# A change to a kernel

A Trainium2 kernel in Tile. Each change is traced through the code before it is run; then its result is given, and at the end why.

## The inputs

The reference program's inputs, by name, type and shape:

~~~text
x: float32 [625, 768]
src: int32 [20625]
dst: int32 [20625]
L0_gnn_W: float32 [768, 768]
L0_gnn_b: float32 [768]
L0_ffn_norm1_w: float32 [768]
L0_ffn_norm3_w: float32 [768]
L0_ffn_gate_w: float32 [8, 768]
L0_ffn_w1: float32 [8, 1024, 768]
L0_ffn_b1: float32 [8, 1024]
L0_ffn_w2: float32 [8, 768, 1024]
L0_ffn_b2: float32 [8, 768]
L0_ffn_w3: float32 [8, 1024, 768]
L0_ffn_b3: float32 [8, 1024]
L0_ffn_fc1_w: float32 [2048, 768]
L0_ffn_fc1_b: float32 [2048]
L0_ffn_fc2_w: float32 [768, 2048]
L0_ffn_fc2_b: float32 [768]
L1_gnn_W_fc: float32 [64, 64]
L1_gnn_attn_l: float32 [12, 64]
L1_gnn_attn_r: float32 [12, 64]
L1_gnn_W_res: float32 [64, 64]
L1_ffn_norm_w: float32 [768]
L1_ffn_router_w: float32 [8, 768]
L1_ffn_gate_w: float32 [8, 1536, 768]
L1_ffn_up_w: float32 [8, 1536, 768]
L1_ffn_down_w: float32 [8, 768, 1536]
~~~

## The kernel

This version passes the check below. Parts that the changes do not touch are left out, as marked.

~~~python
import numpy as np
import concourse.bass as bass
import concourse.tile as tile
from concourse import mybir
from concourse.bass import ds
from concourse.masks import make_identity
F32 = mybir.dt.float32
F16 = mybir.dt.float16
BF16 = mybir.dt.bfloat16
I32 = mybir.dt.int32
U32 = mybir.dt.uint32
AF = mybir.ActivationFunctionType
OP = mybir.AluOpType
AX = mybir.AxisListType
PSUM = bass.MemoryType.PSUM
ENG = mybir.EngineType
P = 128
N = 625
T = 5
NT = T * P
D = 768
C6 = D // P
HF = D // 2
H = 12
DH = 64
NE = 8
EDGES = 20625
ECH = 164
EPN = EDGES // N
WN = 25
NW = N // WN
SLACK = 8
WS = 256.0
IWS = 1.0 / WS
# ... lines 35 to 39 left out
ROWS = NT + P
NF = {"0": 8, "1": 12}
AHEAD = 5
AGB = 4
FAF = 1
LOADS = 6
MAN = 1
GM = 1
S0 = 2
S1 = 3
S2 = 2
# ... lines 51 to 56 stand in the diff
    for r, cap in enumerate(caps):
        out.append([(o, min(P, cap - o)) for o in range(0, cap, P)])
    return out
class Kern:
    def __init__(self, tc, A, caps=None, slack=SLACK):
        self.tc, self.nc, self.A = tc, tc.nc, A
        self.caps = list(caps or CAPS)
        self.bases = [sum(self.caps[:r]) for r in range(NE)]
# ... lines 65 to 72 left out
    def bcast(self, ap, shape, axis):
        for a in sorted(axis if isinstance(axis, (list, tuple)) else [axis]):
            ap = ap.unsqueeze(a)
        return ap.to_broadcast(shape)
    def rsqrt(self, pool, v, n):
        ops, y = self.rsqrt_ops(pool, v, n)
        for f in ops:
            f()
        return y
    def rsqrt_ops(self, pool, v, n, out=None):
        y = pool.tile([P, n], F32, name="rq") if out is None else out
        return [lambda: self.nc.gpsimd.tensor_tensor(y, v, self.half[:, :n], op=OP.pow)], y
    def stats(self, pool, x, mv):
        nc = self.nc
        st = pool.tile([P, 2, 6], F32, name="bn")
        for i in range(2):
            nc.vector.bn_stats(st[:, i, :], x[:, i * HF:(i + 1) * HF])
        nc.vector.bn_aggr(mv, st)
    def split_w(self, st, h, l):
        nc = self.nc
        nc.scalar.activation(h, st, AF.Copy, scale=WS)
        nc.vector.scalar_tensor_tensor(l, st, WS, h, op0=OP.mult, op1=OP.subtract)
    def to_T(self, ps, tag, x, t, th, tl, bufs=2):
        nc = self.nc
        for g in range(2):
            pt = ps.tile([P, 512], F32, name=tag, bufs=bufs)
            for c in range(3):
                k = 3 * g + c
                nc.tensor.transpose(pt[:, c * P:(c + 1) * P], x[:, k * P:(k + 1) * P], self.idf)
            v = pt[:, :3 * P].rearrange("p (c n) -> p c n", c=3)
            hh = th[:, 3 * g:3 * g + 3, t * P:(t + 1) * P]
            nc.scalar.activation(hh, v, AF.Copy)
            nc.vector.tensor_tensor(tl[:, 3 * g:3 * g + 3, t * P:(t + 1) * P], v, hh, op=OP.subtract)
# ... lines 106 to 115 left out
        self.half = pool.tile([P, 2 * T], F32, name="half")
        nc.gpsimd.memset(self.half, -0.5)
        self.idf = pool.tile([P, P], F32, name="idf")
# ... lines 119 to 133 left out
        self.ones_f = pool.tile([P, P], F32, name="ones_f")
# ... lines 135 to 140 left out
        nc.vector.tensor_scalar(self.dummy, self.pidx, float(NT), None, op0=OP.add)
# ... lines 142 to 153 left out
    def gnn0(self, gb):
        tc, nc, A = self.tc, self.nc, self.A
        X = self.X
        with tc.tile_pool(name="g0", bufs=1, reuse_waits="tile") as g0, \
                tc.tile_pool(name="g0s", bufs=2, reuse_waits="tile") as sm, \
                tc.tile_pool(name="g0p", bufs=2, space=PSUM, reuse_waits="tile") as ps:
# ... lines 160 to 165 left out
                w = self.wst.tile([P, 2 * D], F32, name="wst")
# ... lines 167 to 169 left out
            key = g0.tile([P, ECH], F32, name="key")
            low = g0.tile([P, ECH], F16, name="low")
            q_i = g0.tile([P, 2, ECH], I32, name="q_i")
            xTh = g0.tile([P, C6, NT], F16, name="xTh")
            xTl = g0.tile([P, C6, NT], F16, name="xTl")
# ... lines 175 to 183 left out
            mv = g0.tile([P, T, 2], F32, name="mv")
            ve = g0.tile([P, T], F32, name="ve")
# ... lines 186 to 195 left out
                st["nm"] = nm = sm.tile([P, T], F32, name="nm")
# ... lines 197 to 200 left out
                st["xl", t] = xl = sm.tile([P, D], F32, name="xl")
# ... lines 202 to 204 left out
            def drops(k):
                for _ in range(min(k, len(drip))):
                    drip.pop(0)()
            def flip(t):
                xl = st.pop(("xl", t))
                for g in range(2):
                    st["fp", t, g] = pt = ps.tile([P, 512], F32, name="tp")
                    for c in range(3):
                        k = 3 * g + c
                        nc.tensor.transpose(pt[:, c * P:(c + 1) * P], xl[:, k * P:(k + 1) * P], self.idf)
                    nc.scalar.activation(xTh[:, 3 * g:3 * g + 3, t * P:(t + 1) * P],
                                         pt[:, :3 * P].rearrange("p (c n) -> p c n", c=3), AF.Copy)
# ... lines 217 to 236 left out
            def turn(w, lost=False):
                pt = ps.tile([P, 512], F32, name="tp")
                nc.tensor.transpose(pt[:, :P], Cw[:, w, :], self.idf)
                src = pt[:, :WN * T].rearrange("p (d q) -> p q d", q=T)
                ws = slice(w * WN, (w + 1) * WN)
                nc.scalar.activation(CTh[:, :, ws], src, AF.Copy)
                if lost:
                    nc.vector.tensor_tensor(CTl[:, :, ws], src, CTh[:, :, ws], op=OP.subtract)
# ... lines 245 to 379 left out
    def attention(self, xfT, gather):
        tc, nc, A = self.tc, self.nc, self.A
        X = self.X
        xTh, xTl = xfT
        w1n = self.row("norm1", 1)
        w3n = self.row("norm3", 2)
        with tc.tile_pool(name="at", bufs=1, reuse_waits="tile") as at, \
                tc.tile_pool(name="ats", bufs=2, side="right", reuse_waits="tile") as sm, \
                tc.tile_pool(name="atp", bufs=2, space=PSUM, reuse_waits="tile") as ps:
# ... lines 389 to 395 left out
            def moments(t):
                mv = sm.tile([P, 2], F32, name="mv")
                self.stats(sm, X[:, t, :], mv)
                ve = sm.tile([P, 2], F32, name="ve")
                nc.gpsimd.tensor_scalar(ve[:, 0:1], mv[:, 1:2], 1e-5, None, op0=OP.add)
                nc.gpsimd.tensor_scalar(ve[:, 1:2], mv[:, 1:2], 8.0 * (1.0 + 1e-5), 8.0 * 1e-10,
                                        op0=OP.mult, op1=OP.add)
                sh = self.cp.tile([P, 2, 2], F32, name=f"sh{t}")
                self.rsqrt_ops(sm, ve, 2, sh[:, 1, :])[0][0]()
                nc.gpsimd.tensor_scalar(sh[:, 0, :], sh[:, 1, :], mv[:, 0:1], -1.0, op0=OP.mult, op1=OP.mult)
                shifts.append(sh)
# ... lines 407 to 418 left out
                        pt = ps.tile([P, 4, 2 * P], F16, name="pt", bufs=3)
# ... lines 420 to 442 left out
            def drops(k):
                for _ in range(min(k, len(drip))):
                    drip.pop(0)()
# ... lines 446 to 452 left out
                nm = sm.tile([P, 1], F32, name="nm", bufs=4)
# ... lines 454 to 462 left out
            def flip(i):
                pr = pr3[:, i % 3, :]
                PTh = sm.tile([P, T, P], F16, name="PTh", bufs=3)
                PTl = sm.tile([P, T, P], F16, name="PTl", bufs=3)
                for lo, m in ((0, 3), (3, 2)):
                    drops(1)
                    pt = ps.tile([P, 4, P], F32, name="pt", bufs=3)
                    for j in range(m):
                        nc.tensor.transpose(pt[:, j, :], pr[:, (lo + j) * P:(lo + j + 1) * P], self.idf)
                    nc.scalar.activation(PTh[:, lo:lo + m, :], pt[:, :m, :], AF.Copy)
                    nc.vector.tensor_tensor(PTl[:, lo:lo + m, :], pt[:, :m, :], PTh[:, lo:lo + m, :],
                                            op=OP.subtract)
                st["pt", i] = PTh, PTl
# ... lines 476 to 487 left out
                    rd = sm.tile([P, 4], F32, name="rd", bufs=3)
# ... lines 489 to 513 left out
                junk = sm.tile([P, D], F32, name="junk", bufs=1)
# ... lines 515 to 523 left out
            def finish(t):
                st["xf", t] = xf = sm.tile([P, D], F32, name="xf")
                r = st["r", t][:, 0:1]
                if t < T - 1:
                    nc.gpsimd.tensor_scalar(xf, XL[:, t, :], r, None, op0=OP.mult)
                    nc.gpsimd.tensor_tensor(xf, xf, w3n, op=OP.mult)
                else:
                    nc.vector.scalar_tensor_tensor(xf, XL[:, t, :], r, w3n, op0=OP.mult, op1=OP.mult)
                nc.gpsimd.dma_start(self.xf_d[t * P:(t + 1) * P, :], xf)
                nc.gpsimd.tensor_tensor(X[:, t, :], X[:, t, :], XL[:, t, :], op=OP.add)
            def turn(t):
                self.to_T(ps, "pt", st.pop(("xf", t)), t, xTh, xTl, 3)
# ... lines 536 to 554 left out
        xf = sm.tile([P, D], F32, name="xf")
# ... lines 556 to 559 left out
        tc, nc, A = self.tc, self.nc, self.A
        xTh, xTl = xfT
        R = {}
        big = self.rt
        def tl(shape, dt=F32, name="x"):
            return big.tile(shape, dt, name="rt_" + name)
        gst = tl([P, C6, NE], F32, "gst")
        nc.sync.dma_start(gst, A["gate_" + key])
        gw = tl([P, C6, 2, NE], F16, "gw")
# ... lines 569 to 571 left out
        pl = ps.tile([P, T, 2, NE], F32, name="xt", bufs=8 - AGB)
# ... lines 573 to 580 left out
        nc.vector.tensor_reduce(mx, lg, axis=AX.X, op=OP.max)
        nc.vector.tensor_tensor(lg, lg, self.bcast(mx, [P, T, NE], 2), op=OP.subtract)
# ... lines 583 to 585 left out
        nc.vector.tensor_reduce(sm_, pe, axis=AX.X, op=OP.add)
        nc.vector.reciprocal(sm_, sm_)
        nc.vector.tensor_tensor(pe, pe, self.bcast(sm_, [P, T, NE], 2), op=OP.mult)
        top = tl([P, T, NE], F32, "top")
# ... lines 590 to 605 left out
        sel = tl([P, T, NE], F16, "sel")
        nc.vector.tensor_tensor(sel, oh[:, 0], oh[:, 1], op=OP.add)
        pp = ps.tile([P, T + 1, NE], F32, name="xt", bufs=8 - AGB)
# ... lines 609 to 614 left out
        cnt = pos[:, T, :]
# ... lines 616 to 621 left out
        nc.vector.tensor_reduce(rank, cube, axis=AX.X, op=OP.add)
# ... lines 623 to 633 left out
        nc.vector.tensor_reduce(order, cube2, axis=AX.X, op=OP.add)
# ... lines 635 to 639 left out
        nc.vector.tensor_tensor(ov, cnt, capE, op=OP.subtract)
# ... lines 641 to 644 left out
        nc.vector.tensor_reduce(nblk, steps, axis=AX.X, op=OP.add)
        nc.vector.tensor_tensor(cube, self.lt8, self.bcast(nblk, [P, NE, NE], 1), op=OP.mult)
        ovb = tl([P, NE], F32, "ovb")
        nc.vector.tensor_reduce(ovb, cube, axis=AX.X, op=OP.add)
        ovt = tl([P, 1], F32, "ovt")
        nc.vector.tensor_reduce(ovt, nblk, axis=AX.X, op=OP.add)
# ... lines 651 to 654 left out
        nc.vector.tensor_scalar(diff, ovb, float(P), OVF0, op0=OP.mult, op1=OP.add)
# ... lines 656 to 660 left out
        nc.vector.tensor_tensor(ge, ge, self.bcast(diff, [P, T, NE], 1), op=OP.mult)
# ... lines 662 to 686 left out
        pi = ps.tile([P, self.nb, 6], F32, name="xt", bufs=8 - AGB)
# ... lines 688 to 710 left out
        ws = tl([P, nb], F32, "ws" + suf)
# ... lines 712 to 724 left out
        nc, ps = self.nc, self.eps
        xh = self.xp.tile([P, C6, max(self.caps)], F16, name="xh")
        xl = self.xp.tile([P, C6, max(self.caps)], F16, name="xl")
        for ((o, n), b), xg in zip(zip(blocks, ids), xgs):
            for g in range(2):
                pt = ps.tile([P, 3, P], F32, name="xt", bufs=8 - AGB)
# ... lines 731 to 738 left out
        wst, whl = self.wpools[self.wi % len(self.wpools)]
        self.wi += 1
        st = wst.tile([P, 2 * D], F32, name="wst")
        h = whl.tile([P, 2 * D], F16, name="wh")
        l = whl.tile([P, 2 * D], F16, name="wl")
# ... lines 744 to 747 left out
        A, nf = self.A, NF[key]
# ... lines 749 to 769 left out
            self.st_[j] = st = self.wpools[j % len(self.wpools)][0].tile([P, 2 * D], F32, name="wst")
# ... lines 771 to 779 left out
            self.wl_[j] = l = self.wpools[j % len(self.wpools)][1].tile([P, 2 * D], F16, name="wl")
# ... lines 781 to 787 left out
    def stage1(self, key, bt, x, cap, after=None):
        nc, A, ps = self.nc, self.A, self.eps
        xh, xl = x
# ... lines 791 to 832 left out
    def stage2(self, key, h, cap):
        nc, A, ps = self.nc, self.A, self.eps
# ... lines 835 to 837 left out
        for d in range(C6):
# ... lines 839 to 848 left out
            else:
                nc.scalar.activation(yT[:, d, :cap], py[:, 0, :cap], AF.Identity, scale=IWS,
                                     bias=bt[:, 16 + d:17 + d])
# ... lines 852 to 854 left out
    def put_y(self, R, suf, yT, blocks, ids):
        nc, ps = self.nc, self.eps
        for (o, n), b in zip(blocks, ids):
            yr = self.ex.tile([P, D], F32, name="yr", bufs=3)
            for g in range(2):
                pt = ps.tile([P, 3, P], F32, name="xt", bufs=8 - AGB)
                for c in range(3):
                    nc.tensor.transpose(pt[:n, c, :], yT[:, 3 * g + c, o:o + n], self.idf)
                nc.scalar.activation(yr[:n, g * HF:(g + 1) * HF], pt[:n, :, :].rearrange("p c n -> p (c n)"),
                                     AF.Copy, scale=R["ws" + suf][:n, b:b + 1])
# ... lines 865 to 871 stand in the diff
                               skip_runtime_bounds_check_because="ranks are a permutation of the experts")
                for r in range(NE)]
        bl, bi = self.blocks, self.block_ids
        msch = tc.manual_schedule()
        if MAN:
            msch.__enter__()
        bt = self.biases(key, regs[ORDER[0]])
        self.begin([c for r in ORDER for c in self.chunks(key, regs[r])])
        r = ORDER[0]
        x = self.x_of(self.gather(R, "", bl[r], bi[r]), bl[r], bi[r])
        yT = None
        for i, r in enumerate(ORDER):
            q = ORDER[i + 1] if i + 1 < NE else None
            gs = self.gather(R, "", bl[q], bi[q]) if q is not None else None
            def put(o=ORDER[i - 1], i=i, yT=yT):
                if i:
                    self.put_y(R, "", yT, bl[o], bi[o])
            h = self.stage1(key, bt, x, self.caps[r], put)
# ... lines 890 to 895 stand in the diff
        if MAN:
            msch.__exit__(None, None, None)
        big = self.rt
        def tl(shape, dt=F32, name="x"):
            return big.tile(shape, dt, name="rt_" + name)
        ctr = tl([P, 1], F32, "ctr")
        nc.vector.memset(ctr, 0.0)
        n_ov = nc.values_load(R["ovt_i"][0:1, 0:1], min_val=0, max_val=24,
                              skip_runtime_bounds_check_because="a count of blocks of tokens")
        with tc.For_i(0, n_ov, 1) as _:
            a = tl([P, NE], F32, "oa")
            nc.vector.tensor_tensor(a, ctr.to_broadcast([P, NE]), R["ovb"], op=OP.is_ge)
            b = tl([P, NE], F32, "ob")
            nc.vector.tensor_tensor(b, R["ovb"], R["nblk"], op=OP.add)
# ... lines 910 to 923 left out
            for k in range(2):
                for t in range(T):
                    nc.vector.tensor_scalar(so[:, k, t, :], self.iota[:, :P], rel[:, k, t:t + 1], None,
                                            op0=OP.is_equal)
            pi = self.eps.tile([P, 1, 6], F32, name="xt", bufs=8 - AGB)
            for i, (k, t) in enumerate([(k, t) for k in range(2) for t in range(T)]):
                nc.tensor.matmul(pi[:, 0, :], so[:, k, t, :], R["info"][:, k, t, :], start=i == 0, stop=i == 2 * T - 1)
            self.slot_info(tl, R, pi, 1, "o")
            self.begin(self.chunks(key, e))
            xo = self.x_of(self.gather(R, "o", [(0, P)], [0]), [(0, P)], [0])
            ho = self.stage1(key, self.biases(key, e), xo, P)
            yo = self.stage2(key, ho, P)
            self.put_y(R, "o", yo, [(0, P)], [0])
            nc.vector.tensor_scalar(ctr, ctr, 1.0, None, op0=OP.add)
    def shared(self, sm, xfT, acc_d):
        tc, nc, A, ps = self.tc, self.nc, self.A, self.eps
        X = self.X
        xTh, xTl = xfT
        with tc.tile_pool(name="sh", bufs=1, reuse_waits="tile") as sh, tc.tile_pool(name="shs", bufs=2) as ss:
            fb = sh.tile([P, 16], F32, name="fb")
            nc.sync.dma_start(fb, A["fc1_b"])
            b2 = self.row("fc2_b", 3)
            F2h = sh.tile([P, 16, D], F16, name="F2h")
            F2l = sh.tile([P, 16, D], F16, name="F2l")
            zh = sh.tile([P, 16, NT], F16, name="zh")
            zl = sh.tile([P, 16, NT], F16, name="zl")
            half = NT // 2
            for f2 in range(8):
                wh, wl = self.weights(A["fc1"][f2], 2 * D)
# ... lines 953 to 970 left out
                st = self.wst.tile([P, 2 * D], F32, name="wst")
# ... lines 972 to 974 left out
            for t in range(T):
# ... lines 976 to 986 left out
                for g in range(2):
                    hs = slice(g * HF, (g + 1) * HF)
# ... lines 989 to 991 left out
    def layer0(self, stop):
        tc, nc = self.tc, self.nc
        acc_d = tc.dram_tile([ROWS, D], F32, name="acc_d")
        self.xf_d = tc.dram_tile([NT, D], F32, name="xf0_d")
        with tc.tile_pool(name="xfT", bufs=1, side="right", reuse_waits="tile") as xp:
            xTh = xp.tile([P, C6, NT], F16, name="xTh")
            xTl = xp.tile([P, C6, NT], F16, name="xTl")
            with tc.tile_pool(name="g0b", bufs=1, side="right", reuse_waits="tile") as gb:
                gather = self.gnn0(gb)
                nc.gpsimd.dma_start(self.C_d[N:, :], self.zz[:NT - N, :NT])
                nc.gpsimd.dma_start(acc_d[NT:, :], self.zz)
                if stop == "gnn0":
                    with tc.tile_pool(name="gp", bufs=2, space=PSUM) as ps:
                        for t in range(T):
                            gather(t, ps.tile([P, 2, 512], F32, name="s"))
# ... lines 1007 to 1026 stand in the diff
    def dump_tok(self, name, X):
# ... lines 1028 to 1236 stand in the diff
        with tc.tile_pool(name="xfT1", bufs=1, reuse_waits="tile") as xp:
# ... lines 1238 to 1243 stand in the diff
                    tc.tile_pool(name="ps1", bufs=2, space=PSUM, reuse_waits="tile") as self.eps, \
                    tc.tile_pool(name="wst1", bufs=3, reuse_waits="tile") as ws, \
                    tc.tile_pool(name="whl1", bufs=6, reuse_waits="tile") as wl:
                R = self.route("1", None, (xTh, xTl), self.eps)
                self.wpools = [(self.wst, wl), (ws, wl)]
                self.experts("1", R, A["out"])
    def body(self, stop=None):
        tc, nc = self.tc, self.nc
        with tc.tile_pool(name="const", bufs=1, reuse_waits="tile") as cp, \
                tc.tile_pool(name="rows", bufs=2, reuse_waits="tile") as self.rows, \
                tc.tile_pool(name="wst", bufs=3, reuse_waits="tile") as self.wst:
            self.wi, self.cp = 0, cp
            self.consts(cp)
            self.X = cp.tile([P, T, D], F32, name="X")
            self.C_d = tc.dram_tile([NT, NT], F32, name="C_d")
# ... lines 1259 to 1282 left out
    for key, a, b, d in (("0", "L0_ffn_w1", "L0_ffn_w3", "L0_ffn_w2"),
                         ("1", "L1_ffn_gate_w", "L1_ffn_up_w", "L1_ffn_down_w")):
# ... lines 1285 to 1303 left out
    A = {n: nc.dram_tensor(n, a.shape, mybir.dt.from_np(a.dtype), kind="ExternalInput").ap()
         for n, a in arrays.items()}
# ... lines 1306 to 1310 left out
~~~

## The check

Each version is built for the chip and then run in the instruction-level simulator with its race detector on. The run must end, and the outputs must be finite and agree with the reference within bounds. A version can fail by a data race, a semaphore race, a deadlock, NaN or inf, wrong values, a read of memory that it has not written, or a refusal by the build. The simulator fills memory that was never written with NaN and refuses most reads of bytes that still belong to an earlier tile. Tile gives a tile its slot at its first write; tiles of one tag take their slots in the order in which the code first writes them, while other ready work may be reordered; a deadlock over slots is found when the kernel is built. The race detector takes semaphore waits and drains, with what follows from them, as order. Queue order serves between TensorE's matmuls and transposes, except in the row-tile case below; on another engine it does not order a compute instruction's write after an earlier compute instruction's read, whatever the distance. It also counts as data races, when nothing orders them, two engines on one PSUM bank and 32-partition quadrant, reads included; two matmuls from different row tiles of one tiling mode into one bank and quadrant; and two Pool instructions in which different Q7 cores both read or both write the same 16 partitions, the cores being counted from each operand's start partition. A wait on an engine's compute instruction covers its earlier compute instructions. Most reads of SBUF or PSUM bytes last written under another tensor's name are refused, padding included.

## Change 1, to the kernel above

~~~diff
--- before.py
+++ after.py
@@ -51,6 +51,11 @@
 S3 = 1
 S4 = 6
 S5 = 20
+GA = 2
+GB = 1
+GC = 3
+GS = 2
+GF = (3, 4, 6, 5)
 ORDER = [0, 6, 1, 5, 2, 4, 3, 7]
 def blocks_of(caps):
     out = []
@@ -865,7 +870,7 @@
             nc.gpsimd.indirect_dma_start(
                 out=self.acc_d, out_offset=bass.IndirectOffsetOnAxis(ap=R["si" + suf][:n, b:b + 1], axis=0),
                 in_=yr[:n, :], in_offset=None, compute_op=OP.add)
-    def experts(self, key, R, acc_d):
+    def experts(self, key, R, acc_d, between=None):
         tc, nc, A = self.tc, self.nc, self.A
         self.acc_d = acc_d
         regs = [nc.values_load(R["order_i"][0:1, r:r + 1], engines=[ENG.SP], min_val=0, max_val=NE - 1,
@@ -890,6 +895,8 @@
             if q is not None:
                 bt = self.biases(key, regs[q])
                 x = self.x_of(gs, bl[q], bi[q])
+            if between is not None:
+                between(i)
             yT = self.stage2(key, h, self.caps[r])
         r = ORDER[-1]
         self.put_y(R, "", yT, bl[r], bi[r])
@@ -1007,20 +1014,31 @@
                     self.dump_tok("x1", self.X)
                     return
                 self.attention((xTh, xTl), gather)
-            with tc.tile_pool(name="whl", bufs=3, reuse_waits="tile") as whl, \
-                    tc.tile_pool(name="rt0", bufs=1, reuse_waits="tile") as self.rt, \
-                    tc.tile_pool(name="xp0", bufs=2, reuse_waits="tile") as self.xp, \
-                    tc.tile_pool(name="ps0", bufs=2, space=PSUM, reuse_waits="tile") as self.eps:
-                self.wpools = [(self.wst, whl)]
-                R = self.route("0", None, (xTh, xTl), self.eps)
-                self.shared(None, (xTh, xTl), acc_d)
-                with tc.tile_pool(name="ex0", bufs=2, reuse_waits="tile") as self.ex, \
-                        tc.tile_pool(name="wst0", bufs=3, reuse_waits="tile") as ws, \
-                        tc.tile_pool(name="whl0", bufs=3, reuse_waits="tile") as wl:
-                    self.wpools.append((ws, wl))
-                    self.experts("0", R, acc_d)
+            whl_, rt_, xp_, ps_ = (tc.tile_pool(name="whl", bufs=3, reuse_waits="tile"),
+                                   tc.tile_pool(name="rt0", bufs=1, reuse_waits="tile"),
+                                   tc.tile_pool(name="xp0", bufs=2, reuse_waits="tile"),
+                                   tc.tile_pool(name="ps0", bufs=2, space=PSUM, reuse_waits="tile"))
+            whl, self.rt, self.xp, self.eps = (p.__enter__() for p in (whl_, rt_, xp_, ps_))
+            self.wpools = [(self.wst, whl)]
+            R = self.route("0", None, (xTh, xTl), self.eps)
+            self.gnn1_weights(self.eps)
+            self.shared(None, (xTh, xTl), acc_d)
+        self.cpool = tc.tile_pool(name="cnt", bufs=1, side="right", reuse_waits="tile")
+        self.held(self.cpool.__enter__())
+        def between(i):
+            if i == 1:
+                self.counts()
+            if 2 <= i < T + 2:
+                self.absent(i - 2)
+        with tc.tile_pool(name="ex0", bufs=2, reuse_waits="tile") as self.ex, \
+                tc.tile_pool(name="wst0", bufs=3, reuse_waits="tile") as ws, \
+                tc.tile_pool(name="whl0", bufs=3, reuse_waits="tile") as wl:
+            self.wpools.append((ws, wl))
+            self.experts("0", R, acc_d, between)
         for t in range(T):
             nc.sync.dma_start(self.X[:, t, :], acc_d[t * P:(t + 1) * P, :])
+        for p in (ps_, xp_, rt_, whl_):
+            p.__exit__(None, None, None)
     def dump(self, name, src):
         if name in self.A:
             self.nc.sync.dma_start(self.A[name], src)
@@ -1028,209 +1046,280 @@
         if name in self.A:
             for t in range(T):
                 self.nc.sync.dma_start(self.A[name][t * P:(t + 1) * P, :], X[:, t, :])
+    def gnn1_weights(self, ps):
+        tc, nc, A, cp = self.tc, self.nc, self.A, self.cp
+        self.BF = [cp.tile([P, 2 * P], F16, name=f"BF{j}") for j in range(2)]
+        self.BA = [cp.tile([P, C6, 2, 2], F16, name=f"BA{j}") for j in range(2)]
+        with tc.tile_pool(name="gw", bufs=1, reuse_waits="tile") as gw:
+            wf = gw.tile([DH, 2, DH], F32, name="wf")
+            att = gw.tile([DH, 2 * H], F32, name="att")
+            wt = gw.tile([P, 2, DH], F32, name="wt")
+            for i in range(2):
+                nc.sync.dma_start(wf[:, i, :], A["wfc"])
+                nc.sync.dma_start(wt[i * DH:(i + 1) * DH, :, :], A["wt"])
+            nc.sync.dma_start(att, A["attn"])
+            bf = gw.tile([P, 2, 2, DH], F32, name="bf")
+            ba = gw.tile([P, C6, 2, 2], F32, name="ba")
+            nc.vector.memset(bf, 0.0)
+            nc.vector.memset(ba, 0.0)
+            pw = ps.tile([P, T, 2, NE], F32, name="xt", bufs=8 - AGB).rearrange("p t a e -> p (t a e)")[:, :2 * H]
+            nc.tensor.matmul(pw, wf.rearrange("p i d -> p (i d)"), att, start=True, stop=True)
+            for i in range(2):
+                rows = slice(i * DH, (i + 1) * DH)
+                nc.vector.tensor_copy(bf[rows, :, i, :], wt[rows])
+                nc.vector.tensor_copy(ba[rows, :, :, i],
+                                      pw[rows].rearrange("p (w c i) -> p c w i", w=2, i=2)[:, :, :, i])
+            for (h, l), w in ((self.BF, bf.rearrange("p w i d -> p (w i d)")), (self.BA, ba)):
+                nc.vector.tensor_scalar(h, w, WS, None, op0=OP.mult)
+                nc.vector.scalar_tensor_tensor(l, w, WS, h, op0=OP.mult, op1=OP.subtract)
+    def held(self, pool):
+        nc = self.nc
+        self.C = pool.tile([P, T, NT], F32, name="C")
+        self.MK = pool.tile([P, T, NT], BF16, name="MK")
+    def counts(self):
+        nc = self.nc
+        nc.sync.dma_start(self.C, self.C_d.rearrange("(t p) n -> p t n", p=P))
+    def absent(self, t):
+        self.nc.vector.tensor_scalar(self.MK[:, t, :], self.C[:, t, :], 0.0, -1e30, op0=OP.is_equal, op1=OP.mult)
     def gnn1(self, xfT):
         tc, nc, A = self.tc, self.nc, self.A
-        X = self.X
+        X, C, MK = self.X, self.C, self.MK
         oTh, oTl = xfT
         wn = self.row("norm", 4)
         with tc.tile_pool(name="g1", bufs=1, reuse_waits="tile") as g1, \
+                tc.tile_pool(name="g1s", bufs=2, reuse_waits="tile") as gt, \
                 tc.tile_pool(name="g1p", bufs=2, space=PSUM, reuse_waits="tile") as ps:
-            C = g1.tile([P, T, NT], F32, name="C")
-            nc.sync.dma_start(C, self.C_d.rearrange("(t p) n -> p t n", p=P))
-            MK = g1.tile([P, T, NT], BF16, name="MK")
+            RW = [g1.tile([P, H, P], F16, name=f"RW{j}") for j in range(2)]
             FTP = g1.tile([P, T, H * (DH + 1) + P], F32, name="FTP")
             RES = g1.tile([P, T, D], F32, name="RES")
+            AR = g1.tile([P, H, NT], F32, name="AR")
+            xTh = g1.tile([P, C6, NT], F16, name="xTh")
+            xTl = g1.tile([P, C6, NT], F16, name="xTl")
             a12 = g1.tile([P, T, 2, H], F32, name="a12")
-            a1T = g1.tile([H, NT], F32, name="a1T")
+            p2 = g1.tile([P, T, H], F32, name="p2")
+            amax = g1.tile([P, T, H], F32, name="amax")
+            kk = g1.tile([P, T, H], F32, name="kk")
+            bi = g1.tile([P, T, H], F32, name="bi")
+            ek = g1.tile([P, T, H], F32, name="ek")
             mv = g1.tile([P, T, 2], F32, name="mv")
-            nc.gpsimd.memset(FTP[:, :, H * (DH + 1):], 0.0)
+            st, later, drip = {}, {}, []
+            units = [(t, h) for t in range(T) for h in range(H)]
+            n = len(units)
             def fv(t):
                 return FTP[:, t, :H * (DH + 1)].rearrange("p (h d) -> p h d", h=H)
-            with tc.tile_pool(name="g1w", bufs=1, reuse_waits="tile") as gw, tc.tile_pool(name="g1s", bufs=2) as sm:
-                BD = gw.tile([P, C6, 260], F32, name="BD")
-                wf = gw.tile([DH, 2, DH], F32, name="wf")
-                att = gw.tile([DH, 2 * H], F32, name="att")
-                wt = gw.tile([P, 2, DH], F32, name="wt")
-                nc.gpsimd.memset(BD, 0.0)
-                for i in range(2):
-                    nc.sync.dma_start(wf[:, i, :], A["wfc"])
-                    nc.sync.dma_start(wt[i * DH:(i + 1) * DH, :, :], A["wt"])
-                nc.sync.dma_start(att, A["attn"])
-                pw = ps.tile([P, 512], F32, name="pt")
-                nc.tensor.matmul(pw[:, :2 * H], wf.rearrange("p i d -> p (i d)"), att, start=True, stop=True)
-                for i in range(2):
-                    rows = slice(i * DH, (i + 1) * DH)
-                    for w in range(2):
-                        nc.vector.tensor_copy(BD[rows, :, w * P + i * DH:w * P + (i + 1) * DH],
-                                              self.bcast(wt[rows, w, :], [DH, C6, DH], 1))
-                        nc.vector.tensor_copy(BD[rows, :, 256 + 2 * w + i],
-                                              pw[rows, w * H:(w + 1) * H].rearrange("p (c i) -> p c i", i=2)[:, :, i])
-                Bh = gw.tile([P, C6, 260], F16, name="Bh")
-                Bl = gw.tile([P, C6, 260], F16, name="Bl")
-                nc.scalar.activation(Bh, BD, AF.Copy, scale=WS)
-                nc.vector.scalar_tensor_tensor(Bl, BD, WS, Bh, op0=OP.mult, op1=OP.subtract)
-                nc.vector.tensor_scalar(MK, C, 0.0, -1e30, op0=OP.is_equal, op1=OP.mult)
-                xTh = gw.tile([P, C6, NT], F16, name="xTh")
-                xTl = gw.tile([P, C6, NT], F16, name="xTl")
+            def pair():
+                return ps.tile([P, 1024], F32, name="pt", bufs=3)
+            def single():
+                return ps.tile([P, 4, P], F32, name="pa", bufs=2)
+            def drops(k):
+                for _ in range(min(k, len(drip))):
+                    drip.pop(0)()
+            def moments(t):
+                self.stats(gt, X[:, t, :], mv[:, t, :])
+                ve = gt.tile([P, 1], F32, name="ve")
+                nc.gpsimd.tensor_scalar(ve, mv[:, t, 1:2], 1e-5, None, op0=OP.add)
+                ops, r = self.rsqrt_ops(gt, ve, 1)
+                ops[0]()
+                nm = gt.tile([P, 1], F32, name="nm")
+                nc.gpsimd.tensor_scalar(nm, r, mv[:, t, 0:1], -1.0, op0=OP.mult, op1=OP.mult)
+                st["r", t] = r, nm
+            def norm(t):
+                r, nm = st.pop(("r", t))
+                xl = gt.tile([P, D], F32, name="xl")
+                nc.scalar.activation(xl, X[:, t, :], AF.Identity, scale=r, bias=nm)
+                st["xl", t] = xl
+            def turn(x, t, th, tl):
+                pt = pair()
+                for c in range(C6):
+                    o = (c // 3) * 512 + (c % 3) * P
+                    nc.tensor.transpose(pt[:, o:o + P], x[:, c * P:(c + 1) * P], self.idf)
+                tb = slice(t * P, (t + 1) * P)
+                for g in range(2):
+                    v = pt[:, g * 512:g * 512 + 3 * P].rearrange("p (c n) -> p c n", c=3)
+                    nc.scalar.activation(th[:, 3 * g:3 * g + 3, tb], v, AF.Copy)
+                    nc.vector.tensor_tensor(tl[:, 3 * g:3 * g + 3, tb], v, th[:, 3 * g:3 * g + 3, tb], op=OP.subtract)
+            def logits(t):
+                tb = slice(t * P, (t + 1) * P)
+                pl = single()[:, 0, :4 * C6].rearrange("p (c n) -> p c n", c=C6)
+                bh, bl = (b.rearrange("p c w i -> p c (w i)") for b in self.BA)
+                for c in range(C6):
+                    for i, (a, b) in enumerate(((xTh, bh), (xTh, bl), (xTl, bh))):
+                        nc.tensor.matmul(pl[:, c, :], a[:, c, tb], b[:, c, :], start=i == 0, stop=i == 2)
+                nc.vector.tensor_scalar(a12[:, t].rearrange("p w (c i) -> p c w i", i=2),
+                                        pl.rearrange("p c (w i) -> p c w i", w=2), IWS, None, op0=OP.mult)
+            def top():
+                pt = pair()
                 for t in range(T):
-                    self.stats(sm, X[:, t, :], mv[:, t, :])
-                ve = g1.tile([P, T], F32, name="ve")
-                nc.vector.tensor_scalar(ve, mv[:, :, 1], 1e-5, None, op0=OP.add)
-                r = self.rsqrt(g1, ve, T)
-                def norm(t):
-                    xl = sm.tile([P, D], F32, name="xl")
-                    nc.vector.tensor_scalar(xl, X[:, t, :], mv[:, t, 0:1], r[:, t:t + 1],
-                                            op0=OP.subtract, op1=OP.mult)
-                    self.to_T(ps, "pt", xl, t, xTh, xTl)
-                def feats(t):
-                    tb = slice(t * P, (t + 1) * P)
-                    for c in range(C6):
-                        pf = ps.tile([P, 512], F32, name="pf")
-                        for i, (a, b) in enumerate(((xTh, Bh), (xTh, Bl), (xTl, Bh))):
-                            nc.tensor.matmul(pf[:, :260], a[:, c, tb], b[:, c, :], start=i == 0, stop=i == 2)
-                        nc.scalar.activation(fv(t)[:, 2 * c:2 * c + 2, :DH],
-                                             pf[:, :P].rearrange("p (h d) -> p h d", h=2), AF.Copy, scale=IWS)
-                        nc.scalar.activation(RES[:, t, c * P:(c + 1) * P], pf[:, P:2 * P], AF.Copy, scale=IWS)
-                        nc.vector.tensor_scalar(a12[:, t, :, 2 * c:2 * c + 2],
-                                                pf[:, 256:260].rearrange("p (w i) -> p w i", w=2), IWS, None,
-                                                op0=OP.mult)
-                for t in range(T + 1):
-                    if t < T:
-                        norm(t)
-                    if t:
-                        feats(t - 1)
-            with tc.tile_pool(name="g1b", bufs=1, reuse_waits="tile") as gb, tc.tile_pool(name="g1t", bufs=2) as gt:
-                for g in range(2):
-                    pt = ps.tile([P, 512], F32, name="pt")
-                    ts = (0, 1, 2) if g == 0 else (3, 4)
-                    for j, t in enumerate(ts):
-                        nc.tensor.transpose(pt[:H, j * P:(j + 1) * P], a12[:, t, 0, :], self.idf)
-                    nc.vector.tensor_copy(a1T[:, ts[0] * P:(ts[-1] + 1) * P], pt[:H, :len(ts) * P])
-                amx = gb.tile([H, 1], F32, name="amx")
-                nc.vector.tensor_reduce(amx, a1T, axis=AX.X, op=OP.max)
-                sel = gb.tile([H, H, P], F32, name="sel")
-                nc.gpsimd.tensor_copy(sel, self.bcast(self.idf[:H, :H], [H, H, P], 2))
-                am = gb.tile([H, H], F32, name="am")
+                    nc.tensor.transpose(pt[:H, t * P:(t + 1) * P], a12[:, t, 0, :], self.idf)
+                amx = g1.tile([H, 1], F32, name="amx")
+                nc.vector.tensor_reduce(amx, pt[:H, :NT], axis=AX.X, op=OP.max)
+                am = g1.tile([H, H], F32, name="am")
                 nc.vector.tensor_scalar(am, self.idf[:H, :H], amx, None, op0=OP.mult)
-                pm = ps.tile([P, 512], F32, name="pt")
-                nc.tensor.matmul(pm[:, :H], self.ones_f[:H, :], am, start=True, stop=True)
-                amb = gb.tile([P, H], F32, name="amb")
-                nc.vector.tensor_copy(amb, pm[:, :H])
-                p2 = gb.tile([P, T, H], F32, name="p2")
-                nc.vector.tensor_tensor(p2, a12[:, :, 0, :], self.bcast(amb, [P, T, H], 1), op=OP.subtract)
+                pm = single()[:, 0, :H]
+                nc.tensor.matmul(pm, self.ones_f[:H, :], am, start=True, stop=True)
+                nc.vector.tensor_tensor(p2, a12[:, :, 0, :], self.bcast(pm, [P, T, H], 1), op=OP.subtract)
                 nc.scalar.activation(p2, p2, AF.Exp, scale=0.2)
-                AR = gb.tile([P, H, NT], F32, name="AR")
-                amax = gb.tile([P, T, H], F32, name="amax")
-                kk = gb.tile([P, T, H], F32, name="kk")
-                bi = gb.tile([P, T, H], F32, name="bi")
-                ek = gb.tile([P, T, H], F32, name="ek")
-                half = NT // 2
-                def spread(h):
-                    for g in range(2):
-                        pt = ps.tile([P, 512], F32, name="pt")
-                        nc.tensor.matmul(pt[:, :half], sel[:, h, :], a1T[:, g * half:(g + 1) * half],
-                                         start=True, stop=True)
-                        nc.scalar.activation(AR[:, h, g * half:(g + 1) * half], pt[:, :half], AF.Copy)
-                def segmax(t, h):
-                    junk = gt.tile([P, NT], BF16, name="junk")
-                    nc.vector.tensor_tensor_reduce(junk, AR[:, h, :], MK[:, t, :], 1.0, -3e38, op0=OP.add,
-                                                   op1=OP.max, accum_out=amax[:, t, h:h + 1])
-                def guards(t):
-                    nc.vector.tensor_tensor(kk[:, t, :], amax[:, t, :], a12[:, t, 1, :], op=OP.add)
-                    nc.vector.tensor_scalar(kk[:, t, :], kk[:, t, :], 0.0, 0.8, op0=OP.max, op1=OP.mult)
-                    nc.vector.scalar_tensor_tensor(bi[:, t, :], a12[:, t, 1, :], 0.8, kk[:, t, :],
-                                                   op0=OP.mult, op1=OP.subtract)
-                    nc.scalar.activation(ek[:, t, :], kk[:, t, :], AF.Exp, scale=-1.0)
-                units = [(t, h) for t in range(T) for h in range(H)]
-                st = {}
-                def weigh(i):
-                    t, h = units[i]
-                    ex = gt.tile([P, NT], F32, name="ex")
-                    nc.scalar.activation(ex, AR[:, h, :], AF.Exp, scale=0.8, bias=bi[:, t, h:h + 1])
-                    st["ex", i] = ex
-                def mask(i):
-                    t, h = units[i]
-                    ex = st.pop(("ex", i))
-                    em = gt.tile([P, NT], F32, name="em", bufs=3)
-                    nc.vector.scalar_tensor_tensor(em, ex, ek[:, t, h:h + 1], C[:, t, :], op0=OP.max, op1=OP.mult)
-                    st["em", i] = em
-                def flip(i):
-                    em = st.pop(("em", i))
-                    eT = gt.tile([P, T, P], F32, name="eT", bufs=3)
-                    for lo, m in ((0, 3), (3, 2)):
-                        pt = ps.tile([P, 512], F32, name="pt")
-                        for j in range(m):
-                            nc.tensor.transpose(pt[:, j * P:(j + 1) * P], em[:, (lo + j) * P:(lo + j + 1) * P],
-                                                self.idf)
-                        nc.scalar.activation(eT[:, lo:lo + m, :].rearrange("p s n -> p (s n)"), pt[:, :m * P],
-                                             AF.Copy)
-                    st["eT", i] = eT
-                def mix(i):
-                    t, h = units[i]
-                    eT = st.pop(("eT", i))
-                    if h % 4 == 0:
-                        st["pa"] = ps.tile([P, 4, P], F32, name="pa")
-                    pa = st["pa"]
-                    o = h * (DH + 1)
-                    for k in range(T):
-                        nc.tensor.matmul(pa[:, h % 4, :], eT[:, k, :], FTP[:, k, o:o + P],
-                                         start=k == 0, stop=k == T - 1)
-                    if h % 4 == 3:
-                        rd = gt.tile([P, 4], F32, name="rd")
-                        nc.vector.tensor_scalar(rd, pa[:, :, DH], 1e-37, None, op0=OP.max)
-                        nc.vector.reciprocal(rd, rd)
-                        for g in range(4):
-                            hs = slice((h - 3 + g) * DH, (h - 2 + g) * DH)
-                            nc.vector.scalar_tensor_tensor(RES[:, t, hs], pa[:, g, :DH], rd[:, g:g + 1],
-                                                           RES[:, t, hs], op0=OP.mult, op1=OP.add)
-                def close(t):
-                    x = X[:, t, :]
-                    nc.vector.scalar_tensor_tensor(x, RES[:, t, :], 0.0, x, op0=OP.max, op1=OP.add)
-                    self.stats(gt, x, mv[:, t, :])
-                    ve = gt.tile([P, 2], F32, name="ve")
-                    v = mv[:, t, 1:2]
-                    nc.vector.tensor_scalar(ve[:, 0:1], v, 1e-5, None, op0=OP.add)
-                    nc.vector.tensor_scalar(ve[:, 1:2], v, 1.0 + 1e-6, 1e-11, op0=OP.mult, op1=OP.add)
-                    r = self.rsqrt(gt, ve, 2)
-                    xf = RES[:, t, :]
-                    nc.vector.tensor_scalar(xf, x, mv[:, t, 0:1], r[:, 1:2], op0=OP.subtract, op1=OP.mult)
-                    nc.vector.tensor_tensor(xf, xf, wn, op=OP.mult)
-                    nc.gpsimd.dma_start(self.xf_d[t * P:(t + 1) * P, :], xf)
-                    nm = gt.tile([P, 2], F32, name="nm")
-                    nc.vector.tensor_scalar(nm[:, 0:1], r[:, 0:1], 1.0, None, op0=OP.add)
-                    nc.vector.tensor_tensor(nm[:, 1:2], mv[:, t, 0:1], r[:, 0:1], op=OP.mult)
-                    nc.vector.tensor_scalar(x, x, nm[:, 0:1], nm[:, 1:2], op0=OP.mult, op1=OP.subtract)
-                    nc.gpsimd.dma_start(A["out"][t * P:(t + 1) * P, :], x)
-                for h in range(H):
-                    spread(h)
-                    segmax(0, h)
-                guards(0)
-                for t in range(T):
-                    nc.vector.tensor_tensor(fv(t)[:, :, :DH], fv(t)[:, :, :DH],
-                                            self.bcast(p2[:, t, :], [P, H, DH], 2), op=OP.mult)
-                    nc.vector.tensor_copy(fv(t)[:, :, DH], p2[:, t, :])
-                n = len(units)
-                for i in range(n + 7):
-                    if i < n:
-                        t, h = units[i]
-                        weigh(i)
-                    if 0 <= i - 1 < n:
-                        mask(i - 1)
-                    if i < n:
-                        if t + 1 < T:
-                            segmax(t + 1, h)
-                            if h == H - 1:
-                                guards(t + 1)
-                    if 0 <= i - 2 < n:
-                        flip(i - 2)
-                    if 0 <= i - 3 < n:
-                        mix(i - 3)
-                        if units[i - 3][1] == H - 1:
-                            close(units[i - 3][0])
-                    j = i - 7
-                    if j >= 0 and units[j][1] == H - 1:
-                        t = units[j][0]
-                        self.to_T(ps, "pt", RES[:, t, :], t, oTh, oTl)
+            def spread(t):
+                tb = slice(t * P, (t + 1) * P)
+                for g in range(3):
+                    if g % 2 == 0:
+                        pt = pair()
+                    v = pt[:, g % 2 * 512:(g % 2 + 1) * 512].rearrange("p (h n) -> p h n", h=4)
+                    for j in range(4):
+                        h = 4 * g + j
+                        for i, (w, x) in enumerate(((0, xTh), (0, xTl), (1, xTh))):
+                            nc.tensor.matmul(v[:, j, :], RW[w][:, h, :], x[:, h // 2, tb], start=i == 0, stop=i == 2)
+                    dst = AR[:, 4 * g:4 * g + 4, tb]
+                    if g < GS:
+                        nc.scalar.activation(dst, v, AF.Copy, scale=IWS)
+                    else:
+                        nc.vector.tensor_scalar(dst, v, IWS, None, op0=OP.mult)
+            def feats(t):
+                tb = slice(t * P, (t + 1) * P)
+                for c0, m in ((0, 4), (4, 2)):
+                    if m == 4:
+                        pf = pair().rearrange("p (c n) -> p c n", c=4)
+                    else:
+                        pf = single().rearrange("p c n -> p (c n)").rearrange("p (c n) -> p c n", c=2)
+                    for c in range(m):
+                        for i, (a, b) in enumerate(((xTh, 0), (xTh, 1), (xTl, 0))):
+                            nc.tensor.matmul(pf[:, c, :], a[:, c0 + c, tb], self.BF[b], start=i == 0, stop=i == 2)
+                    hs = slice(2 * c0, 2 * c0 + 2 * m)
+                    nc.scalar.activation(RES[:, t, c0 * P:(c0 + m) * P].rearrange("p (c n) -> p c n", c=m),
+                                         pf[:, :, P:], AF.Copy, scale=IWS)
+                    if m == 4:
+                        nc.vector.tensor_tensor(fv(t)[:, hs, :DH].rearrange("p (c i) d -> p c i d", i=2),
+                                                pf[:, :, :P].rearrange("p c (i d) -> p c i d", i=2),
+                                                self.bcast(p2[:, t, hs].rearrange("p (c i) -> p c i", i=2),
+                                                           [P, m, 2, DH], 3), op=OP.mult)
+                    else:
+                        for j in range(2 * m):
+                            h = 2 * c0 + j
+                            nc.scalar.activation(fv(t)[:, h, :DH], pf[:, j // 2, j % 2 * DH:(j % 2 + 1) * DH], AF.Copy,
+                                                 scale=p2[:, t, h:h + 1])
+            def segmax(i):
+                t, h = units[i]
+                junk = gt.tile([P, NT], BF16, name="junk")
+                nc.vector.tensor_tensor_reduce(junk, AR[:, h, :], MK[:, t, :], 1.0, -3e38, op0=OP.add,
+                                               op1=OP.max, accum_out=amax[:, t, h:h + 1])
+            def guards(t):
+                k = kk[:, t, :]
+                nc.vector.tensor_tensor(k, amax[:, t, :], a12[:, t, 1, :], op=OP.add)
+                nc.vector.tensor_scalar(k, k, 0.0, 0.8, op0=OP.max, op1=OP.mult)
+                nc.vector.scalar_tensor_tensor(bi[:, t, :], a12[:, t, 1, :], 0.8, k, op0=OP.mult, op1=OP.subtract)
+                nc.scalar.activation(ek[:, t, :], k, AF.Exp, scale=-1.0)
+            def weigh(i):
+                t, h = units[i]
+                st["ex", i] = ex = gt.tile([P, NT], F32, name="ex", bufs=3)
+                nc.scalar.activation(ex, AR[:, h, :], AF.Exp, scale=0.8, bias=bi[:, t, h:h + 1])
+            def mask(i):
+                t, h = units[i]
+                st["em", i] = em = gt.tile([P, NT], F32, name="em", bufs=3)
+                nc.vector.scalar_tensor_tensor(em, st.pop(("ex", i)), ek[:, t, h:h + 1], C[:, t, :],
+                                               op0=OP.max, op1=OP.mult)
+            def flip(i):
+                em = st.pop(("em", i))
+                st["eT", i] = eT = gt.tile([P, T, P], F32, name="eT", bufs=3)
+                pt = pair()
+                for j in range(T):
+                    nc.tensor.transpose(pt[:, j * P:(j + 1) * P], em[:, j * P:(j + 1) * P], self.idf)
+                nc.scalar.activation(eT.rearrange("p s n -> p (s n)"), pt[:, :NT], AF.Copy)
+            def mix(i):
+                t, h = units[i]
+                eT = st.pop(("eT", i))
+                if h % 4 == 0:
+                    st["pa"] = single()
+                pa = st["pa"]
+                o = h * (DH + 1)
+                for k in range(T):
+                    nc.tensor.matmul(pa[:, h % 4, :], eT[:, k, :], FTP[:, k, o:o + P], start=k == 0, stop=k == T - 1)
+                if h % 4 == 3:
+                    rd = gt.tile([P, 4], F32, name="rd", bufs=3)
+                    def add(g):
+                        hs = slice((h - 3 + g) * DH, (h - 2 + g) * DH)
+                        return lambda: nc.vector.scalar_tensor_tensor(RES[:, t, hs], pa[:, g, :DH], rd[:, g:g + 1],
+                                                                      RES[:, t, hs], op0=OP.mult, op1=OP.add)
+                    drip.append(lambda: nc.vector.tensor_scalar(rd, pa[:, :, DH], 1e-37, None, op0=OP.max))
+                    drip.append(lambda: nc.vector.reciprocal(rd, rd))
+                    drip.extend(add(g) for g in range(4))
+            def close(t):
+                x = X[:, t, :]
+                nc.vector.scalar_tensor_tensor(x, RES[:, t, :], 0.0, x, op0=OP.max, op1=OP.add)
+                self.stats(gt, x, mv[:, t, :])
+                ve = gt.tile([P, 2], F32, name="ve2")
+                v = mv[:, t, 1:2]
+                nc.gpsimd.tensor_scalar(ve[:, 0:1], v, 1e-5, None, op0=OP.add)
+                nc.gpsimd.tensor_scalar(ve[:, 1:2], v, 1.0 + 1e-6, 1e-11, op0=OP.mult, op1=OP.add)
+                ops, r = self.rsqrt_ops(gt, ve, 2)
+                ops[0]()
+                nm = gt.tile([P, 3], F32, name="nm3")
+                nc.gpsimd.tensor_scalar(nm[:, 0:2], r, mv[:, t, 0:1], -1.0, op0=OP.mult, op1=OP.mult)
+                nc.gpsimd.tensor_scalar(nm[:, 2:3], r[:, 0:1], 1.0, None, op0=OP.add)
+                st["cl", t] = r, nm
+            def tokens(t):
+                r, nm = st["cl", t]
+                xf = RES[:, t, :]
+                nc.scalar.activation(xf, X[:, t, :], AF.Identity, scale=r[:, 1:2], bias=nm[:, 1:2])
+                eng = nc.gpsimd if t < T - 1 else nc.vector
+                eng.tensor_tensor(xf, xf, wn, op=OP.mult)
+                nc.gpsimd.dma_start(self.xf_d[t * P:(t + 1) * P, :], xf)
+            def base(t):
+                r, nm = st.pop(("cl", t))
+                x = X[:, t, :]
+                nc.scalar.activation(x, x, AF.Identity, scale=nm[:, 2:3], bias=nm[:, 0:1])
+                nc.gpsimd.dma_start(A["out"][t * P:(t + 1) * P, :], x)
+            msch = tc.manual_schedule()
+            msch.__enter__()
+            nc.gpsimd.memset(FTP[:, :, H * (DH + 1):], 0.0)
+            for r, b in zip(RW, self.BA):
+                nc.vector.tensor_copy(r.rearrange("p (c i) n -> p c i n", i=2), self.bcast(b[:, :, 0, :], [P, C6, 2, P], 3))
+            warm = gt.tile([P, 1], F32, name="warm")
+            nc.scalar.activation(warm, self.half[:, 0:1], AF.Exp)
+            for i in range(T + GC):
+                if i < T:
+                    moments(i)
+                if 0 <= i - GB < T:
+                    norm(i - GB)
+                if 0 <= i - GB - 1 < T:
+                    turn(st.pop(("xl", i - GB - 1)), i - GB - 1, xTh, xTl)
+                if 0 <= i - GC < T:
+                    logits(i - GC)
+                    spread(i - GC)
+            top()
+            nc.vector.tensor_scalar(FTP[:, :, :H * (DH + 1)].rearrange("p t (h d) -> p t h d", h=H)[:, :, :, DH], p2, WS,
+                                    None, op0=OP.mult)
+            for h in range(H):
+                segmax(h)
+                if h % 2 and h // 2 < T:
+                    feats(h // 2)
+            guards(0)
+            for s in range(GA):
+                segmax(H + s)
+            for s in range(n + 3):
+                if s < n:
+                    weigh(s)
+                if 0 <= s - 1 < n:
+                    mask(s - 1)
+                if 0 <= s - 2 < n:
+                    flip(s - 2)
+                i = s + H + GA
+                if s < n and i < n:
+                    segmax(i)
+                    if units[i][1] == H - 1:
+                        guards(units[i][0])
+                drops(2)
+                if 0 <= s - 3 < n:
+                    mix(s - 3)
+                    t, h = units[s - 3]
+                    if h == H - 1:
+                        far = GF if t < T - 1 else (0, 0, 0, 0)
+                        for d, f in zip(far, (close, tokens, lambda t: turn(RES[:, t, :], t, oTh, oTl), base)):
+                            later.setdefault(s + d, []).append((f, t))
+                for f, t in later.pop(s, ()):
+                    drops(len(drip))
+                    f(t)
+            assert not later and not drip
+            msch.__exit__(None, None, None)
     def layer1(self):
         tc, nc, A = self.tc, self.nc, self.A
         self.xf_d = tc.dram_tile([NT, D], F32, name="xf1_d")
@@ -1238,6 +1327,7 @@
             xTh = xp.tile([P, C6, NT], F16, name="xTh")
             xTl = xp.tile([P, C6, NT], F16, name="xTl")
             self.gnn1((xTh, xTl))
+            self.cpool.__exit__(None, None, None)
             with tc.tile_pool(name="rt1", bufs=1, reuse_waits="tile") as self.rt, \
                     tc.tile_pool(name="ex1", bufs=2, reuse_waits="tile") as self.ex, \
                     tc.tile_pool(name="xp1", bufs=2, reuse_waits="tile") as self.xp, \
~~~

### Trace

1. Hunks in order.
   - Constants GA, GB, GC, GS, GF are added.
   - `experts` takes `between` and calls it after `x_of` and before `stage2`.
   - `layer0` enters `whl`, `rt0`, `xp0`, `ps0` by hand, calls `gnn1_weights` between `route` and `shared`, leaves `xfT`, opens right-side pool `cnt`, and exits the four pools after the reload of `X`.
   - `gnn1_weights`, `held`, `counts`, `absent` are new: tiles BF0/BF1, BA0/BA1 in `cp`, pool `gw`, one PSUM tile of tag "xt", and C and MK in `cnt`.
   - `gnn1` is rewritten: PSUM tags "pt" (3 x 4 KiB) and "pa" (2 x 2 KiB), manual schedule, new tiles RW, queues `drip` and `later`.
   - `layer1` exits `cpool` after `gnn1`.

2. `between`. Trips i = 0..7: i=1 loads C, i=2..6 run `absent(0..4)`, i=7 does nothing. All five slices of MK are written, and C wholly, before `gnn1`. The rows `self.C_d[N:, :]` are zeroed in layer0 as before, and C_d is a Tile DRAM tile, so the load depends on its writers. The call for layer 1 passes nothing, so `between is not None` skips it.

3. Pools. Are the stacks nested? The four pools go to the left side while `xfT` is on the right. `xfT` leaves the right before `cnt` enters it. `ex0`, `wst0`, `whl0` open after and close before the exits, which run ps, xp, rt, whl, the reverse of entry. `cpool` exits while `xfT1` is on the left. C's slot may cover xTh's bytes, whose last readers (`route`, `shared`) precede in program order, so its first write waits for work that does not depend on it.

4. `gnn1_weights`. `pw` is `[P, T, 2, NE]` flattened to 80 columns, 24 used, one bank; the matmul is lhsT [64,128] by [64,24], giving [128,24]. Column w*12+2c+i maps by `"p (w c i) -> p c w i"` to [64,6,2], matching `ba[rows, :, :, i]`. `bf[rows, :, i, :]` takes [64,2,64] from `wt[rows]`. Both are zeroed first, so BF and BA are block diagonal without unset bytes. Reads of PSUM are on Vector, legal by the Trainium skill's PSUM page. Each instruction has one quadrant start, 0 or 64, for all its operands.

5. PSUM in `gnn1`: `pair` is 1024 fp32 = 2 banks, times 3 = 6; `single` is 1 bank, times 2; total 8, the per-partition limit. Matmul pieces: `turn` writes at 0,128,256,512,640,768; `top` and `flip` at 0..512 in steps of 128; `spread` puts four 128-column blocks in one bank; `feats` puts 256 columns at 0,256,512,768. None crosses a bank. Groups sharing a bank are finished one before the next starts, and a later `start` clears bits, not data.

6. Bank collisions. Could `feats` have ScalarE read `pf[:, :, P:]` while Vector reads `pf[:, :, :P]` of the same banks? The page on collisions counts read against read. Tile serializes any same-bank pair of two engines within a tensor, and the two reads are of one tile, so an edge joins them. `turn` reads the same bank on both engines, but Vector also needs `th`, which ScalarE writes. `mix` writes `pa` slots 0..3, and only Vector reads them.

7. Opening loop, `range(8)`. i=0: moments(0). i=1: moments(1), norm(0). i=2: moments(2), norm(1), turn(0). i=3: adds logits(0), spread(0). i=7: logits(4), spread(4). At i=2 the third "rq" and "nm" need slot 0, whose reader norm(0) was issued at i=1. At i=3 norm(2) needs xl slot 0, read by turn(0) at i=2. No tile waits on a later line.

8. `spread`. RW[w][:, h, :] repeats column BA[:, c, 0, i] 128 times, h = 2c+i, and `x[:, h // 2, tb]` is the matching chunk. The product, scaled by IWS, is a1 of the nodes in tb on all partitions: AR[:, h, tb]. g=0,1 fill a pair, g=2 half of a second; the unwritten half is not read. Five trips cover 640 columns.

9. `top`. Five transposes of [128,12] fill pt[:12, 0:640]; the reduction reads just those. `pm` is [128,12]; the subtraction has one PSUM input. p2 is ready before `feats`.

10. FTP. Are all columns written before `mix` reads `FTP[:, k, o:o + P]`? Head 11: o=715, to 843 of 908. Pad 780..907 is memset; column DH of each head is p2*WS; `feats` at h=1,3,5,7,9 covers t=0..4, heads 0..7 by Vector and 8..11 by ScalarE. Numerator and denominator both carry WS, which cancels in the reciprocal; RES takes IWS.

11. Unit loop. Before it, segmax runs 0..13; inside, i=s+14, so 14..59 at s=0..45. guards(1) comes at s=9, before weigh(12) at s=12. ex, em, eT have three slots with consumers one step later. s=62 runs mix(59).

12. `drip`. After mix of h=3 at s=6 it holds 6 entries, dropped at s=7,8,9. The next `pa` comes at s=7 on the other slot; the one after, at s=11, reuses a slot whose readers were all issued by s=9. At the last step, `drops(len(drip))` empties the queue before `close(4)`, so the assertion holds. For t=0, h=11 is at s=14: close 17, tokens 18, base 19, turn 20; the six adds are out by 17. For t=3, s=50, ending at 56.

13. Closing algebra: nm[0:2] = -r*mean, nm[2] = r0+1; xf = x*r1+nm1, and out = x*(1+r0)+nm0, equal to the removed form. `tokens` reads X before `base` overwrites it. GpSimd touches SBUF only, all 128 partitions.

14. Operand shapes: the largest have three free dims, for instance `[P, m, 2, DH]`. The SBUF page describes operands as step/count pairs with the partition count apart, up to a 4-D layout, and the DVE state page names three 3-D patterns for tensor_tensor. They fit.

15. Space. In `experts`, xfT's 15360 B give way to C and MK, 19200 B, while `shared` alone holds 90112 B in F2 and z, so the peak is elsewhere. In `gnn1`: g1 is 6144+18160+15360+30720+15360 plus about 1800, near 87.5 KB; g1s near 32 KB; C/MK 19200, xfT1 15360, wst 18432, X 15360. That is about 188 KB before rows and constants, against roughly 213 KB. The constants are partly left out, so the total cannot be formed; nothing printed exceeds it.

16. Weighing. No step ends in a failure. The riskiest new access is the paired ScalarE and Vector read of one `pf` in `feats`, closed by Tile's same-bank ordering within a tile. The remaining doubt is space in `gnn1`. The forecast is a pass.

Verdict before the run: it passes the check (chance of passing: 77 in 100).

### Result

The version passed the check.

## Why change 1 passed

A near version produced NaN or inf:

~~~text
NonfiniteError: rd_13935 has 15 nonfinite elements, 11.71875%
~~~

From that version to this one (the hunks that bear on the fault; 11 others are left out):

~~~diff
--- before.py
+++ after.py
@@ -1220,5 +1240,5 @@
                         return lambda: nc.vector.scalar_tensor_tensor(RES[:, t, hs], pa[:, g, :DH], rd[:, g:g + 1],
                                                                       RES[:, t, hs], op0=OP.mult, op1=OP.add)
-                    drip.append(lambda: nc.vector.tensor_scalar(rd, pa[:, :, DH], 1e-37, IWS, op0=OP.max, op1=OP.mult))
+                    drip.append(lambda: nc.vector.tensor_scalar(rd, pa[:, :, DH], 1e-37, None, op0=OP.max))
                     drip.append(lambda: nc.vector.reciprocal(rd, rd))
                     drip.extend(add(g) for g in range(4))
~~~

The place most easily broken is the normaliser of rows that have no edges. `nc.gpsimd.dma_start(self.C_d[N:, :], self.zz[:NT - N, :NT])` zeroes the last 640 - 625 = 15 rows, so in tile t=4 `em` is zero there and `pa[:, :, DH]` is 0.

The passing line, `tensor_scalar(rd, pa[:, :, DH], 1e-37, None, op0=OP.max)`, leaves 1e-37. Its reciprocal is 1e37, finite, and the zero numerator times it adds 0 to `RES`.

The near version multiplied by IWS after the floor: 1e-37/256 is about 3.9e-40, whose reciprocal, about 2.6e39, exceeds the fp32 maximum of about 3.4e38. That is inf. The message fits: 15 elements at 11.71875% means 128 elements, likely one column `rd[:, g:g + 1]` with the 15 padding rows. The deciding rule is fp32 range applied to the code's constants; the message reports only nonfinite elements in `rd`.

Dropping IWS is also right in scale. `BF` carries WS into the numerator and the `DH` column is `p2` times WS, so they cancel. The near version's scale cannot be judged here, since 11 of its hunks are left out.

On a chip. No chip run of this version is shown, and a pass in the simulator leaves that open.

The trace in hindsight. One wording is false: step 12's "the six adds" are six queued entries, a floor, a reciprocal and four adds; its timing holds. Step 10 comes closest to what decides the case: "both carry WS, which cancels in the reciprocal" justifies the missing IWS. No step follows a padding row, whose zero sum meets the 1e-37 floor, so the inf risk was never closed. Step 16 instead names the paired reads in `feats` as riskiest. Step 15 rests partly on left-out lines, as it says for the constants, and its "the peak is elsewhere" has no full sum for `experts`; the pass settles that the build finds space.

To carry over. When a change moves a scale across a floor that guards a reciprocal, evaluate floor times scale and its reciprocal against the fp32 range for rows whose sum is zero, such as padding, and check that numerator and denominator still carry the same factor.
